# A change to a kernel

A Trainium2 kernel in raw Bass. Each change is traced through the code before it is run; then its result is given, and at the end why.

## The inputs

The reference program's inputs, by name, type and shape:

~~~text
x: float32 [3125, 16]
src: int32 [103125]
dst: int32 [103125]
edge_attr_16: float32 [103125, 16]
edge_attr_6: float32 [103125, 6]
edge_type_8: int32 [103125]
L0_gnn_W1: float32 [16, 48]
L0_gnn_b1: float32 [48]
L0_gnn_W2: float32 [48, 32]
L0_gnn_b2: float32 [32]
L0_gnn_Wfc: float32 [32, 16]
L0_gnn_bfc: float32 [16]
L1_gnn_kW1: float32 [6, 128]
L1_gnn_kb1: float32 [128]
L1_gnn_kW2: float32 [128, 128]
L1_gnn_kb2: float32 [128]
L1_gnn_kW3: float32 [128, 256]
L1_gnn_kb3: float32 [256]
L1_gnn_root_W: float32 [4, 16, 16]
L1_gnn_root_b: float32 [4, 16]
L2_gnn_W1: float32 [8, 16, 32]
L2_gnn_root1: float32 [16, 32]
L2_gnn_b1: float32 [32]
L2_gnn_W2: float32 [8, 32, 16]
L2_gnn_root2: float32 [32, 16]
L2_gnn_b2: float32 [16]
L3_gnn_W_msg: float32 [16, 256]
L3_gnn_b_msg: float32 [256]
L3_gnn_W_attn: float32 [16, 256]
L3_gnn_b_attn: float32 [256]
~~~

## The kernel

This version passes the check below. Parts that the changes do not touch are left out, as marked.

~~~python
from contextlib import ExitStack
import concourse.bass as bass
from concourse import mybir
F32 = mybir.dt.float32
F16 = mybir.dt.float16
BF16 = mybir.dt.bfloat16
I32 = mybir.dt.int32
ALU = mybir.AluOpType
ACT = mybir.ActivationFunctionType
AX_X = mybir.AxisListType.X
P = 128
N, E, LAT = 3125, 103125, 16
NP, NT = 125, 25
COLS = -(-E // P)
CH = 26
NCH = COLS // CH
# ... lines 17 to 24 left out
J3 = 13
N3 = COLS // J3
CC = 256
STAGES = [("gcn1", 16, "plain"), ("gcn2", 32, "plain")] + [(f"nnconv{i}", 16, "mlp") for i in range(DEPTH)] \
    + [("rgcn1", 32, "weighted"), ("rgcn2", 16, "weighted")]
NEAR, FAR = 5, 5
BLOCK = NEAR * P
PICK = {"gcn1": (10, 2), "gcn2": (12, 4)}
PICK.update({f"nnconv{i}": (8, 2) for i in range(DEPTH)})
MAXPICK = max(m for m, _ in PICK.values())
assert BLOCK * FAR >= N
assert NP * NT == N and NCH * CH == COLS and N3 * J3 == COLS and NCH % 2 == 1
# ... lines 37 to 45 left out
def over_chunks3(eng, body):
    body(0, 0)
    body(1, 1)
    with eng.Fori(1, N3 // 2 - 1) as turn:
        body(turn * 2, 0)
        body(turn * 2 + 1, 1)
    body(N3 - 2, 0)
    body(N3 - 1, 1)
# ... lines 54 to 65 left out
def known(k):
    return isinstance(k, int)
def half(k):
    return k // 2
def build(nc, x, src, srcT, dst, ends, etype, eaT, efT, W1, b1, W2, b2, Wfc, bfc, kW1, kb1, kW2, kb2, kW3, kb3,
          rootW, rootb, RW1, Rroot1, Rb1, RW2, Rroot2, Rb2, Wm, bm, Wa, ba, out, upto=9):
    with ExitStack() as ctx:
        def sb(name, shape, dt=F32):
            return ctx.enter_context(nc.sbuf_tensor(name, shape, dt))
        def sem(name):
            return ctx.enter_context(nc.semaphore(name))
        def dram(name, shape, dt=F32):
            return nc.dram_tensor(name, shape, dt, kind="Internal").ap()
        table16 = dram("table16", [N, 16])
        table32 = dram("table32", [N, 32])
        rel32 = dram("rel32", [N * REL, 32])
        rel16 = dram("rel16", [N * REL, 16])
        sums16 = dram("sums16", [P * COLS, 16])
        sums32 = dram("sums32", [P * COLS, 32])
        dst_rows = dram("dst_rows", [P, COLS])
        end_index = dram("end_index", [P, COLS], I32)
        neg_flags = dram("neg_flags", [P, COLS])
        attn_table = dram("attn_table", [N, 3 * CC])
        pick_index = dram("pick_index", [COLS * P], F16)
        h2_dram = dram("h2_dram", [KD, COLS * P])
        rel_index = dram("rel_index", [P, COLS], I32)
        tables = [table16, table32] + [table16] * DEPTH + [rel32, rel16]
# ... lines 93 to 99 stand in the diff
        deg = sb("deg", [NP, NT])
        dinv = sb("dinv", [NP, NT])
        inv_deg = sb("inv_deg", [NP, NT])
        X = sb("X", [NP, NT, 16])
        nodes = sb("nodes", [NP, NT, 16])
        pace = sb("pace", [1, 2])
        chain = sb("chain", [P, P])
        fix_index = sb("fix_index", [P, 1], I32)
        end_of = sb("end_of", [P, 2, J3], I32)
        W1s = sb("W1s", [16, 48]); W2s = sb("W2s", [48, 32]); Wfcs = sb("Wfcs", [32, 16])
        b1s = sb("b1s", [NP, 48]); b2s = sb("b2s", [NP, 32]); bfcs = sb("bfcs", [NP, 16])
        kW1s = sb("kW1s", [6, KD]); kW2s = sb("kW2s", [KD, KD]); kW3s = sb("kW3s", [KD, CC])
        kb1s = sb("kb1s", [KD, 1]); kb2s = sb("kb2s", [KD, 1])
        kb3s = sb("kb3s", [1, CC]); kb3p = sb("kb3p", [1, 3, CC], BF16); kb3r = sb("kb3r", [1, 2, CC])
        kb3w = sb("kb3w", [3, 2, CC], BF16)
        ones3 = sb("ones3", [3, P], BF16)
        rootWs = sb("rootWs", [16, DEPTH, 16]); rootbs = sb("rootbs", [NP, DEPTH, 16])
        RW1s = sb("RW1s", [16, REL, 32]); Rroot1s = sb("Rroot1s", [16, 32]); Rb1s = sb("Rb1s", [NP, 32])
        RW2s = sb("RW2s", [32, REL, 16]); Rroot2s = sb("Rroot2s", [32, 16]); Rb2s = sb("Rb2s", [NP, 16])
        index = sb("index", [P, 2, CH], I32)
        ARENA = 40700
# ... lines 121 to 127 stand in the diff
            for d in shape:
                n *= d
            full = n
            if dt in (BF16, F16):
# ... lines 132 to 138 stand in the diff
            if len(shape) == 2:
                v = v.rearrange("p (a b) -> p a b", a=shape[0])
            if len(shape) == 3:
                v = v.rearrange("p (a b c) -> p a b c", a=shape[0], b=shape[1])
            return v
        rows = [[carve(P, CH, 32) for _ in range(2)] for _ in range(1)][0]
        scan_in = carve(P, 32, CH + 1)
        scan_flag = carve(P, 32, CH + 1)
        scan_out = carve(P, 32, CH + 1)
        scanned_rows = [carve(P, CH, 32) for _ in range(2)]
        h1s = [carve(KD, 2 * P) for _ in range(H_RING)]
        shared = at[0]
        ysb = carve(NP, NT, CC)
        at[0] = shared
        h2s = [carve(KD, CH * P) for _ in range(2)]
        hot = [carve(P, NEAR, MAXPICK * P, dt=BF16) for _ in range(2)]
        table_f = carve(P, FAR * NEAR, 32)
        table_r = carve(P, FAR * NEAR, 32)
        table_p = [carve(P, FAR * NEAR, 32, dt=BF16) for _ in range(3)]
        pick_in = [carve(P, MAXPICK * P, dt=F16) for _ in range(2)]
        kept = [carve(P, 480) for _ in range(2)]
        feat = carve(NP, NT, 48)
        shared = at[0]
        prod = [carve(P, 2, CC) for _ in range(2)]
        agg = carve(NP, NT, 32)
        tmp = carve(NP, NT, 48)
        featT = carve(48, N)
        far_off = [carve(P, MAXPICK * P, dt=BF16) for _ in range(2)]
        rest_ = at[0]
        at[0] = shared
        eaTs = [carve(6, CH * P) for _ in range(2)]
        at[0] = rest_
        stat = sb("stat", [NP, 4, NT]); stat3 = sb("stat3", [1, 1])
        at[0] = 0
# ... lines 173 to 177 left out
        relf = [carve(P, COLS) for _ in range(REL)]
        relsum = [carve(P, COLS) for _ in range(REL)]
# ... lines 180 to 186 left out
        iota_n = carve(P, N + 1, dt=I32)
        node_row = carve(P, N + 1)
        edge_rows = [carve(NP, COLS) for _ in range(2)]
        hits = carve(NP, COLS); hits_n = carve(P, N + 1)
        small = carve(P, 64)
        firstrow_i = carve(P, P, dt=I32); lastrow_i = carve(P, P, dt=I32)
        firstrow = carve(P, P); lastrow = carve(P, P)
        iota_c = carve(P, P, dt=I32); colno = carve(P, P)
        intake = carve(P, P); intake2 = carve(P, P)
        nexti = carve(P, 1, dt=I32)
        part_i = carve(P, 1, dt=I32)
        want_i = carve(NP, NT + 1, dt=I32); want = carve(NP, NT + 1)
        rowno_f = carve(NP, NT + 1); rowno = carve(NP, NT + 1, dt=I32)
        lower = carve(NP, NT + 1)
        lastf = carve(P, 2, REL)
        inout = carve(P, 2, REL)
        nodeq = carve(NP, NT); nodeq2 = carve(NP, NT); nodeq3 = carve(NP, NT)
# ... lines 204 to 213 stand in the diff
        efTs = [carve(17, J3 * P) for _ in range(2)]
        zeros = carve(NP, 3 * CC)
        neg_in = [carve(P, J3) for _ in range(2)]
        Wcat = carve(17, 2, CC)
        at[0] = 0
        lastT = carve(P, 3, 2 * P)
        chainT = carve(P, 2 * P); peakT = carve(P, 2 * P); decT = carve(P, 2 * P); riseT = carve(P, 2 * P)
        denT = carve(P, 2 * P); numT = carve(P, 2 * P)
        shiftT = carve(P, 3, 2 * (P + 1))
        cin = carve(P, 3, CC); own = carve(P, 3 * CC); both = carve(P, 3 * CC)
        ea_ = carve(P, CC); eb_ = carve(P, CC)
        assert at[0] <= 2 * CC * (J3 + 1)
        at[0] = AFTER_PEAK
        node_att = carve(NP, NT, 2 * CC)
        nohas = carve(NP, NT)
        at[0] = 2 * CC * (J3 + 1) * 2
        summed = carve(NP, NT, 16); summed2 = carve(NP, NT, 16)
        colfirst, collast, nextfirst, spanval, partno, ones1, spaneq, spanneg = (small[:, i:i + 1] for i in range(8))
        ps = ctx.enter_context(nc.psum_tensor("ps", [P, 8, 512], F32))
# ... lines 233 to 238 left out
        paced = sem("paced")
# ... lines 240 to 263 left out
        hot_made = sem("hot_made"); picked = sem("picked"); masked = sem("masked"); kept_rows = sem("kept_rows")
        h2_stored = [sem(f"h2_stored{s}") for s in range(2)]; h2_loaded = [sem(f"h2_loaded{s}") for s in range(2)]
        pre_dma = sem("pre_dma"); pre_gather = [sem("pre_gather0"), sem("pre_gather1")]
        nexti_cleared = sem("nexti_cleared"); kb3_split = sem("kb3_split"); dstf_made = sem("dstf_made")
        relidx_made = sem("relidx_made"); rowno_made = sem("rowno_made"); below_made = sem("below_made")
        ends_counted = sem("ends_counted")
        pre_pe = sem("pre_pe"); pre_pe2 = sem("pre_pe2"); pre_pool = sem("pre_pool")
        out_done = sem("out_done")
        L3_loaded = [sem(f"L3_loaded{s}") for s in range(2)]
        end_loaded = [sem(f"end_loaded{s}") for s in range(2)]
        zeroed = sem("zeroed"); zeros_made = sem("zeros_made"); Wcat_loaded = sem("Wcat_loaded")
        x_gathered = [sem(f"x_gathered{s}") for s in range(2)]
# ... lines 276 to 283 stand in the diff
        tail_gather = sem("tail_gather"); tail_scatter = sem("tail_scatter"); tail_ready = sem("tail_ready")
        shift_made = sem("shift_made"); own_cleared = sem("own_cleared"); fixed = sem("fixed")
        endidx_made = sem("endidx_made"); negf_made = sem("negf_made")
        DENSE = [(16, [(W1s[:, :], 48, 2)]), (48, [(W2s[:, :], 32, 2)]), (32, [(Wfcs[:, :], 16, 2)])] \
            + [(16, [(rootWs[:, i, :], 16, 7)]) for i in range(DEPTH)] \
            + [(16, [(Rroot1s[:, :], 32, 4)]), (32, [(Rroot2s[:, :], 16, 4)])]
        REL_W = {7: (RW1s[:, :, :].rearrange("p r c -> p (r c)"), 256), 8: (RW2s[:, :, :].rearrange("p r c -> p (r c)"), 128)}
        GROUP = 4
        NG = -(-NT // GROUP)
        def dense_out(bank, width, t):
            per = 512 // width
            return ps[0:NP, bank + t // per, (t % per) * width:(t % per + 1) * width]
        def dense_all(bank, width):
            per = 512 // width
            for t0 in range(0, NT, per):
                n = min(per, NT - t0)
                yield t0, n, ps[0:NP, bank + t0 // per, 0:n * width].rearrange("p (t c) -> p t c", c=width)
# ... lines 301 to 334 left out
        def _(sp):
            for to, frm in LOADS:
                sp.dma_start(to, frm).then_inc(loaded, 16)
# ... lines 338 to 354 left out
            for st, (name, C, kind) in enumerate(STAGES[:upto]):
                sums = sums16 if C == 16 else sums32
                sums_v = sums.rearrange("(p k u) c -> p k (u c)", k=NCH, u=CH)
# ... lines 358 to 370 left out
                m, _ = PICK.get(name, (0, 0))
                D = CH - m
                if m:
                    sp.wait_ge(table_written, 16 * (st + 1))
                    full = N // P
# ... lines 376 to 378 left out
                    sp.dma_start(tf[0:N - full * P, full, :], tables[st][full * P:N, :]).then_inc(table_back, 16)
# ... lines 380 to 387 left out
                def body(k, s):
                    if not isinstance(k, int) or k >= 2:
                        sp.wait_ge(gathered[s], half(k) * (16 * D) + gb[s])
                    elif st:
                        sp.wait_ge(gathered[s], gb[s])
                    sp.dma_start(index[:, s, :], idx_v[:, k, :]).then_inc(index_loaded[s], 16)
                    more = m and (not known(k) or k + 1 < NCH)
                    if more and (not known(k) or st or k >= 1):
                        sp.wait_ge(hot_made, k * NEAR + NEAR * NCH * st)
                    if st == 0 and (not known(k) or k >= 2):
                        sp.wait_ge(h1_ready, k * PAIRS - PAIRS)
                    if kind == "mlp":
                        if not known(k) or k >= 2:
# ... lines 401 to 428 left out
            for half_, (w, b) in enumerate(((Wa, ba), (Wm, bm))):
                sp.dma_start(Wcat[0:16, half_, :], w).then_inc(Wcat_loaded, 16)
                sp.dma_start(Wcat[16:17, half_, :], b.rearrange("(a n) -> a n", a=1)).then_inc(Wcat_loaded, 16)
            sp.wait_ge(zeros_made, 1)
            for t in range(NT):
                sp.dma_start(attn_table[t * NP:(t + 1) * NP, :], zeros).then_inc(zeroed, 16)
            src3 = src.rearrange("p (k u) -> p k u", u=J3)
            end3 = end_index.rearrange("p (k u) -> p k u", u=J3)
            neg3 = neg_flags.rearrange("p (k u) -> p k u", u=J3)
            ef3 = efT.rearrange("c (k n) -> c k n", k=N3)
            def load_end(k, s):
                if not known(k) or k >= 2:
                    sp.wait_ge(scattered, k * (16 * J3) - 16 * J3)
                sp.dma_start(end_of[:, s, :], end3[:, k, :]).then_inc(end_loaded[s], 16)
            def load3(k, s):
# ... lines 444 to 452 stand in the diff
                sp.dma_start(efTs[s], ef3[:, k, :]).then_inc(L3_loaded[s], 16)
                if not known(k) or k >= 1:
                    load_end(k - 1, 1 - s)
            over_chunks3(sp, load3)
            load_end(N3 - 1, 1)
            sp.wait_ge(tail_scatter, 16)
            sp.dma_start(node_att, attn_table.rearrange("(p t) c -> p t c", t=NT)[:, :, CC:3 * CC]).then_inc(tail_dma, 16)
            sp.wait_ge(out_done, 1)
            sp.dma_start(out.rearrange("(p t) c -> p t c", t=NT), X[:, :, :]).then_inc(tail_dma, 16)
            sp.wait_ge(tail_dma, 32)
        @block.gpsimd
        def _(pool):
            nc.gpsimd.iota(iota_n, [[1, N + 1]], base=0, channel_multiplier=0).then_inc(pre_pool, 1)
# ... lines 466 to 478 left out
            for st, (name, C, kind) in enumerate(STAGES[:upto]):
                ib = [16 * (HALF + 1) * st, 16 * HALF * st]
                pool.wait_ge(table_written, 16 * (st + 1))
                def body(k, s):
                    pool.wait_ge(index_loaded[s], half(k) * 16 + (ib[s] + 16))
# ... lines 484 to 489 left out
                    if not isinstance(k, int):
                        pool.wait_ge(paced, k + (1 + (NCH - 5) * st - 2))
                        nc.gpsimd.tensor_tensor(pace[0:1, 0:1], pace[0:1, 1:2], pace[0:1, 1:2], ALU.add).then_inc(paced, 1)
                    for u in range(CH - PICK.get(name, (0, 0))[0]):
                        r = rows[s].rearrange("p a b -> p (a b)")
                        nc.gpsimd.indirect_dma_start(r[:, u * C:(u + 1) * C], None, tables[st],
                                                     bass.IndirectOffsetOnAxis(index[:, s, u:u + 1], 0))\
# ... lines 497 to 502 left out
                    pool.wait_ge(h1_ready, NCH * PAIRS)
                for t in range(NT):
                    nc.gpsimd.indirect_dma_start(aggf[:, t * C:(t + 1) * C], None, sums16 if C == 16 else sums32,
                                                 bass.IndirectOffsetOnAxis(last_edge[:, t:t + 1], 0)).then_inc(agg_gathered, 16)
            pool.wait_ge(table_written, 16 * 9)
            paced0 = 1 + (NCH - 5) * len(STAGES)
            def gather3(k, s):
                for u in range(J3):
                    nc.gpsimd.indirect_dma_start(xrows[s][:, u * 16:(u + 1) * 16], None, table16,
                                                 bass.IndirectOffsetOnAxis(index[:, s, u:u + 1], 0)).then_inc(x_gathered[s], 16)
            def scatter3(s):
                for u in range(J3):
                    nc.gpsimd.indirect_dma_start(attn_table, bass.IndirectOffsetOnAxis(end_of[:, s, u:u + 1], 0),
# ... lines 516 to 543 stand in the diff
            scatter3(1)
            pool.wait_ge(scattered, 16 * J3 * N3)
            pool.wait_ge(own_cleared, 1)
            nc.gpsimd.indirect_dma_start(own, None, attn_table, bass.IndirectOffsetOnAxis(fix_index[:, :], 0),
                                         bounds_check=N - 1, oob_is_err=False).then_inc(tail_gather, 16)
            pool.wait_ge(fixed, 1)
            nc.gpsimd.indirect_dma_start(attn_table, bass.IndirectOffsetOnAxis(fix_index[:, :], 0), both, None,
                                         bounds_check=N - 1, oob_is_err=False).then_inc(tail_scatter, 16)
        @block.scalar
        def _(act):
            def dense_copies(d):
                cin = DENSE[d][0]
                for g in range(NG):
# ... lines 557 to 560 left out
                    nc.scalar.activation(featT[0:cin, g * GROUP * NP:g * GROUP * NP + n], ps[0:cin, g % 2, 0:n],
# ... lines 562 to 566 left out
            def hots(st, k, s):
# ... lines 568 to 570 left out
                act.wait_ge(pick_loaded[s], half(k) * 16 + (16 * ((HALF + 1) if s == 0 else HALF) * st + 16))
                act.wait_ge(picked, (k * groups + (gb_ - groups)) if not known(k) or k >= 2 else gb_)
                for near in range(NEAR + 1):
                    if near < NEAR:
                        act.wait_ge(hot_made, k * NEAR + (NEAR * NCH * st + max(near - 1, 0)))
                        nc.scalar.activation(far_off[near % 2][:, 0:m * P], pick_in[s][:, 0:m * P], ACT.Abs,
                                             bias=neg_lanes[:, near:near + 1]).then_inc(off_made, 1)
                    if near:
                        act.wait_ge(off_made, k * NEAR + (NEAR * NCH * (st - 2) + near))
                        nc.scalar.activation(hot[s][:, near - 1, 0:m * P], far_off[(near - 1) % 2][:, 0:m * P], ACT.Relu,
                                             bias=1.0, scale=-1.0).then_inc(hot_made, 1)
            def make_h1(q, s, i):
# ... lines 583 to 585 left out
                if not known(q) or q >= b:
                    act.wait_ge(h2_ready, q + (1 - b))
                nc.scalar.activation(h1s[slot], ps[:, H1_BANKS[slot], 0:2 * P], ACT.Gelu_apprx_tanh, bias=kb1s[:, 0:1])\
                    .then_inc(h1_made, 1)
            def make_h2(q, s, i):
                act.wait_ge(h2_ready, q + 1)
                slot, place = ring(H_RING, s, i), (i % PAIRS) * 2 * P
                nc.scalar.activation(h2s[s if i >= 0 else 1 - s][:, place:place + 2 * P], ps[:, H2_BANKS[slot], 0:2 * P],
                                     ACT.Gelu_apprx_tanh, bias=kb2s[:, 0:1]).then_inc(h2_made, 1)
# ... lines 595 to 597 left out
            def mlp(k, s):
                for i in range(PAIRS):
                    q = k * PAIRS + i
                    make_h1(q, s, i)
                    if not (known(k) and q < 2):
                        make_h2(k * PAIRS + (i - 2), s, i - 2)
                    if i == 1 and (not known(k) or k >= 1):
                        store_h2(k - 1, 1 - s)
                    if i == 1 and (not known(k) or k >= 2):
                        act.wait_ge(h2_stored[s], half(k) * 16)
# ... lines 608 to 615 left out
            for d in range(DEPTH):
# ... lines 617 to 620 left out
                def chunk(k, s):
                    if not known(k) or k + 2 < NCH:
# ... lines 623 to 626 left out
                    act.wait_ge(stored[s], half(k) * 16 + 16 * ((HALF + 1) if s == 0 else HALF) * st)
                    nc.scalar.activation(o, so[:, :, 1:CH + 1].rearrange("p c u -> p u c"), ACT.Copy).then_inc(rows_scanned, 1)
                act.wait_ge(lanes_made, 1)
                hots(st, 0, 0)
                hots(st, 1, 1)
                over_chunks(act, chunk)
                act.wait_ge(to_gelu, d + 1)
                nc.scalar.activation(nodes[:, :, :], tmp[:, :, 0:16], ACT.Gelu_apprx_tanh).then_inc(gelu_done, 1)
            sqrt(3)
            for n, d in enumerate((7, 8)):
                if upto <= 6 + n:
                    return
                dense_copies(d)
                w = REL_W[d][1]
                for t in range(NT):
                    act.wait_ge(y_ready, NT * n + t + 1)
# ... lines 643 to 674 stand in the diff
            nc.scalar.activation(decT, decT, ACT.Exp).then_inc(tail_act, 1)
            act.wait_ge(tail_dve, 3)
            nc.scalar.activation(ea_, ea_, ACT.Exp).then_inc(tail_act, 1)
            act.wait_ge(tail_dve, 4)
            nc.scalar.activation(eb_, eb_, ACT.Exp).then_inc(tail_act, 1)
            sqrt(5)
        @block.tensor
        def _(pe):
            pe.wait_ge(loaded, 16 * len(LOADS))
            pe.wait_ge(pre_pool, 5)
            pe.wait_ge(below_made, 1)
            for t in range(NT + 1):
                m = nc.tensor.matmul(ps[0:NP, 6, t:t + 1], hits_n[:, t:t + NT * (NP - 1) + 1:NT], ones1, start=True, stop=True)
            m.then_inc(pre_pe, 1)
            pe.wait_ge(ends_counted, 1)
            nc.tensor.matmul(ps[:, 7, 0:REL], intake, lastf[:, 0, :], start=True, stop=True)
            nc.tensor.matmul(ps[:, 7, REL:2 * REL], intake2, lastf[:, 1, :], start=True, stop=True).then_inc(pre_pe, 1)
            def dense(d):
# ... lines 693 to 695 left out
                for g in range(NG):
                    if NG * d + g >= 2:
                        pe.wait_ge(featT_ready, NG * d + g - 1)
                    for j in range(min(GROUP, NT - g * GROUP)):
                        m = nc.tensor.transpose(ps[0:cin, g % 2, j * NP:(j + 1) * NP],
# ... lines 701 to 708 left out
                if d in REL_W:
                    n = d - 7
                    W, width = REL_W[d]
                    for t in range(NT):
                        if NT * n + t >= 2:
                            pe.wait_ge(y_taken, NT * n + t - 1)
                        nc.tensor.matmul(ps[0:NP, 2 + t % 2, 0:width], featT[0:cin, t * NP:(t + 1) * NP], W,
                                         start=True, stop=True).then_inc(y_ready, 1)
            def picks(st, k, s):
# ... lines 718 to 720 left out
                def tile(g, per, bank, t):
                    def go():
                        if g == 0 and t == 0:
                            pe.wait_ge(hot_made, k * NEAR + (NEAR * NCH * st + NEAR))
                        if t == 0:
                            before = groups_before(st) + g + 1 - groups
                            if not known(k) or k * groups + before > 0:
                                pe.wait_ge(masked, k * groups + before)
                        to = ps[:, bank, t * FAR * C:(t + 1) * FAR * C]
                        c = g * per + t
                        for near in range(NEAR):
                            for q in range(3):
                                part = table_p[q].rearrange("p a b -> p (a b)")[:, 0:FAR * NEAR * C]\
                                    .rearrange("p (n x) -> p n x", n=NEAR)
                                mm = nc.tensor.matmul(to, hot[s][:, near, c * P:(c + 1) * P], part[:, near, :],
# ... lines 736 to 747 left out
            def span_sums(st, C):
                pe.wait_ge(rows_scanned, NCH * (st + 1))
                last = scanned_rows[0].rearrange("p a b -> p (a b)")[:, (CH - 1) * C:CH * C]
                for t in range(NT):
                    m = nc.tensor.matmul(dense_out(span_bank(C), C, t), spans[:, t:t + NT * (NP - 1) + 1:NT], last,
                                         start=True, stop=True)
                m.then_inc(spans_summed, 1)
            for st, (name, C, kind) in enumerate(STAGES[:upto]):
                if kind == "mlp":
# ... lines 757 to 759 left out
                    def third(q, b, s, i):
                        before = ago(W_RING, s, i)
                        if not known(q) or q0 + q >= before:
                            pe.wait_ge(prod_done, q + (q0 + 1 - before))
                        nc.tensor.matmul(ps[:, b, :], ones3[:, :], kb3w[:, :, :].rearrange("p a b -> p (a b)"),
                                         start=True, stop=False, skip_group_check=True)
                        for j in range(2):
                            m = nc.tensor.matmul(ps[:, b, j * CC:(j + 1) * CC], h2s[s][:, (2 * i + j) * P:(2 * i + j + 1) * P], kW3s[:, :],
# ... lines 768 to 770 left out
                    def body(k, s):
                        lb = [16 * (HALF + 1) * d, 16 * HALF * d]
                        pe.wait_ge(h2_loaded[s], half(k) * 16 + (lb[s] + 16))
                        tiles = picks(st, k + 1, 1 - s) if not known(k) or k + 1 < NCH else []
# ... lines 775 to 779 left out
                if st == 0:
                    start_picks(st)
                    def first(q, s, i):
                        b = ago(H_RING, s, i)
                        if not known(q) or q >= b:
                            pe.wait_ge(h1_made, q + (1 - b))
                        nc.tensor.matmul(ps[:, H1_BANKS[ring(H_RING, s, i)], 0:2 * P], kW1s[:, :],
                                         eaTs[s][:, i * 2 * P:(i + 1) * 2 * P], start=True, stop=True).then_inc(h1_ready, 1)
                    def second(q, s, i):
                        slot, b = ring(H_RING, s, i), ago(H_RING, s, i)
                        pe.wait_ge(h1_made, q + 1)
                        if not known(q) or q >= b:
                            pe.wait_ge(h2_made, q + (1 - b))
                        nc.tensor.matmul(ps[:, H2_BANKS[slot], 0:2 * P], kW2s[:, :], h1s[slot], start=True, stop=True)\
                            .then_inc(h2_ready, 1)
                    def body0(k, s):
                        pe.wait_ge(ea_loaded[s], half(k) * 16 + 16)
                        tiles = picks(0, k + 1, 1 - s) if not known(k) or k + 1 < NCH else []
                        for i in range(PAIRS):
# ... lines 799 to 802 left out
                            if not (known(k) and q < 2):
# ... lines 804 to 807 left out
                if st == 1:
                    start_picks(st)
                    def body1(k, s):
                        if not known(k) or k + 1 < NCH:
                            for tile in picks(1, k + 1, 1 - s):
                                tile()
                    over_chunks(pe, body1)
                if kind == "weighted":
                    dense(st + 1)
                span_sums(st, C)
                if st == 0:
                    dense(0)
                    dense(1)
                if st == 1:
# ... lines 822 to 830 stand in the diff
                        pe.wait_ge(scored, k * J3 + (u - back_ + 1))
                    nc.tensor.matmul(ps[:, u % RING, :], efTs[s][:, u * P:(u + 1) * P],
                                     Wcat.rearrange("p a b -> p (a b)"), start=True, stop=True).then_inc(wa_ready, 1)
            over_chunks3(pe, body3)
            pe.wait_ge(num_done, N3)
            pe.wait_ge(scored, N3 * J3)
# ... lines 837 to 843 stand in the diff
                    m = nc.tensor.transpose(ps[:, 1 + q, h * P:(h + 1) * P], st_, ident[:, :])
            m.then_inc(tail_pe, 1)
            pe.wait_ge(shift_made, 1)
            for q in range(3):
                for h in range(2):
                    m = nc.tensor.transpose(ps[:, 3 + q, h * P:(h + 1) * P], shiftT[:, q, h * (P + 1):h * (P + 1) + P], ident[:, :])
            m.then_inc(tail_pe, 1)
        @block.vector
        def _(dve):
            v = nc.vector
            n_made = [0]
            def step(ins):
                ins.then_inc(made, 1)
                n_made[0] += 1
                dve.wait_ge(made, n_made[0])
            v.memset(nexti, -1).then_inc(nexti_cleared, 1)
            v.memset(pace[:, :], 0.0).then_inc(paced, 1)
# ... lines 861 to 864 left out
            step(v.tensor_tensor(kb3r[:, 0, :], kb3s[:, :], kb3p[:, 0, :], ALU.subtract))
            step(v.tensor_copy(kb3p[:, 1, :], kb3r[:, 0, :]))
            step(v.tensor_tensor(kb3r[:, 1, :], kb3r[:, 0, :], kb3p[:, 1, :], ALU.subtract))
# ... lines 868 to 893 left out
            step(v.tensor_copy(rowno_f, ps[0:NP, 6, 0:NT + 1]))
# ... lines 895 to 903 left out
            step(v.tensor_tensor(deg[:, :], lower[:, 1:NT + 1], lower[:, 0:NT], ALU.subtract))
# ... lines 905 to 919 left out
            step(v.tensor_scalar(spans[:, :], node_row[:, 0:N], spanneg, None, ALU.is_equal))
# ... lines 921 to 964 left out
            step(v.tensor_copy(inout.rearrange("p a b -> p (a b)"), ps[:, 7, 0:2 * REL]))
# ... lines 966 to 985 left out
            def layernorm(y, square=None):
                sq = tmp[:, :, 32:48] if square is None else square
                step(v.tensor_reduce(stat[:, 0, :], y, AX_X, ALU.add))
                step(v.tensor_scalar(stat[:, 0, :], stat[:, 0, :], 1.0 / 16, None, ALU.mult))
                step(v.tensor_tensor(y, y, over_t(stat[:, 0, :], 16), ALU.subtract))
# ... lines 991 to 1004 left out
            def add_dense(d, y, bank, width, other=None):
                dve.wait_ge(dense_done, d + 1)
                for t0, n, piece in dense_all(bank, width):
                    step(v.tensor_tensor(y[:, t0:t0 + n, :], (y if other is None else other)[:, t0:t0 + n, :], piece, ALU.add))
            def edge_sums(st, C, kind):
# ... lines 1010 to 1020 left out
                def make_hot(k, s):
                    if kind == "mlp":
                        return
                    dve.wait_ge(pick_loaded[s], half(k) * 16 + (16 * ((HALF + 1) if s == 0 else HALF) * st + 16))
                    if not known(k) or k >= 2 or st:
                        dve.wait_ge(picked, k * groups + (groups_before(st) - (groups if (not known(k) or k >= 2) else k * groups)))
# ... lines 1027 to 1029 left out
                def keep(k, s):
# ... lines 1031 to 1033 left out
                    for g, c0, per, bank in pick_groups(st):
                        dve.wait_ge(picked, k * groups + (gb_ + g + 1))
                        kk = kept[g % 2][:, 0:per * FAR * C]
                        if not known(k) or k * groups + gb_ + g >= 2:
                            dve.wait_ge(kept_rows, k * groups + (gb_ + g - 1))
                        v.tensor_tensor(kk.rearrange("p (u f c) -> p u f c", u=per, f=FAR),
                                        ps[:, bank, 0:per * FAR * C].rearrange("p (u f c) -> p u f c", u=per, f=FAR),
# ... lines 1041 to 1045 left out
                if m:
# ... lines 1047 to 1060 left out
                    def rest(q, frm):
                        for near in range(NEAR):
                            step(v.tensor_tensor(tr[:, near], frm[:, near], tp[q][:, near], ALU.subtract))
# ... lines 1064 to 1072 left out
                def body(k, s):
# ... lines 1074 to 1080 left out
                    if kind == "mlp":
                        dve.wait_ge(gathered[s], half(k) * (16 * D) + (gb[s] + 16 * D))
                        if m:
                            dve.wait_ge(kept_rows, k * groups + (groups_before(st) + groups))
                        for i in range(PAIRS + 1):
                            b = (PAIRS * s + i) % 2
                            if i < PAIRS:
# ... lines 1088 to 1091 left out
                                v.tensor_tensor(prod[b].rearrange("p t (i o) -> p t i o", i=16),
                                                ps[:, W_BANKS[ring(W_RING, s, i)], :].rearrange("p (t i o) -> p t i o", t=2, i=16),
# ... lines 1094 to 1102 left out
                    else:
                        dve.wait_ge(gathered[s], half(k) * (16 * D) + (gb[s] + 16 * D))
                        if m:
                            dve.wait_ge(kept_rows, k * groups + (groups_before(st) + groups))
                        to = sin3[:, :, 1:CH + 1].rearrange("p c u -> p u c")
                        if kind == "weighted":
                            w = weight[:, :].rearrange("p (k u) -> p k u", u=CH)[:, k, :]
                            v.tensor_tensor(to, r, w.unsqueeze(2).broadcast_to([P, CH, C]), ALU.mult).then_inc(rows_taken, 1)
                        else:
                            v.tensor_copy(to, r).then_inc(rows_taken, 1)
# ... lines 1113 to 1123 left out
                    if not isinstance(k, int) or k >= 2 or st:
                        dve.wait_ge(stored[s], half(k) * 16 + sb0)
                    v.tensor_copy(o, sout3[:, :, 1:CH + 1].rearrange("p c u -> p u c")).then_inc(rows_scanned, 1)
                def chunk(k, s):
                    if m and (not known(k) or k + 2 < NCH):
                        make_hot(k + 2, s)
                    body(k, s)
                    if m and (not known(k) or k + 1 < NCH):
# ... lines 1132 to 1168 left out
            for d in range(DEPTH):
# ... lines 1170 to 1181 left out
                v.tensor_tensor(tmp[:, :, 0:16], a, ps[0:NP, 7, 0:NT * 16].rearrange("p (t c) -> p t c", c=16),
# ... lines 1183 to 1191 left out
                edge_sums(6, 32, "weighted")
                a = finish_sums(6, 32)
                step(v.tensor_tensor(a, a, over_c(Rb1s[:, :], NT, 32), ALU.add))
                add_dense(7, a, 4, 32)
                dve.wait_ge(table_written, 16 * 7)
                step(v.tensor_scalar(feat[:, :, 0:32], a, 0.0, None, ALU.max))
                v.memset(stat[:, 1, :], 0.0).then_inc(table_ready, 1)
                v.memset(stat[:, 2, :], 0.0).then_inc(feat_ready, 1)
            if upto > 7:
                edge_sums(7, 16, "weighted")
                a = finish_sums(7, 16)
                step(v.tensor_tensor(a, a, over_c(Rb2s[:, :], NT, 16), ALU.add))
                add_dense(8, a, 4, 16)
# ... lines 1205 to 1216 stand in the diff
            step(v.memset(zeros, 0.0))
            v.memset(stat[:, 0, :], 0.0).then_inc(zeros_made, 1)
            v.memset(stat[:, 1, :], 0.0).then_inc(tail_ready, 1)
            v.memset(stat[:, 2, :], 0.0).then_inc(table_ready, 1)
            def score(k, s):
                dve.wait_ge(x_gathered[s], half(k) * (16 * J3) + 16 * J3)
                if not known(k) or k >= 2:
                    dve.wait_ge(rows_made, k * 3 - 3)
                for u in range(J3):
# ... lines 1226 to 1250 stand in the diff
                dve.wait_ge(decay_exp, k + 1)
                v.tensor_tensor_scan(scores[s][:, 0, :], decay, scores[s][:, 0, :], 0.0, ALU.mult, ALU.add).then_inc(den_done, 1)
                v.tensor_tensor_scan(scores[s][:, 1, :], decay, scores[s][:, 1, :], 0.0, ALU.mult, ALU.add).then_inc(num_done, 1)
                dve.wait_ge(den_done, k + 1)
# ... lines 1255 to 1260 stand in the diff
                step(v.tensor_copy(lastT[:, q, :], ps[:, q, 0:2 * P]))
            step(v.tensor_copy(chainT.rearrange("p (a b) -> p a b", a=2), chain[:, :].unsqueeze(1).broadcast_to([P, 2, P])))
            step(v.tensor_tensor_scan(peakT, chainT, lastT[:, 0, :], 0.0, ALU.add, ALU.max))
            v.tensor_tensor(riseT, lastT[:, 0, :], peakT, ALU.subtract).then_inc(tail_dve, 1)
            step(v.memset(decT, -BIG))
            cT, kT, xT = (a.rearrange("p (a b) -> p a b", a=2) for a in (chainT, peakT, decT))
            step(v.tensor_tensor(xT[:, :, 1:P], cT[:, :, 1:P], kT[:, :, 0:P - 1], ALU.add))
            v.tensor_tensor(xT[:, :, 1:P], xT[:, :, 1:P], kT[:, :, 1:P], ALU.subtract).then_inc(tail_dve, 1)
            dve.wait_ge(tail_act, 2)
            step(v.tensor_tensor(denT, lastT[:, 1, :], riseT, ALU.mult))
            step(v.tensor_tensor(numT, lastT[:, 2, :], riseT, ALU.mult))
            step(v.tensor_tensor_scan(lastT[:, 1, :], decT, denT, 0.0, ALU.mult, ALU.add))
            step(v.tensor_tensor_scan(lastT[:, 2, :], decT, numT, 0.0, ALU.mult, ALU.add))
            step(v.memset(shiftT, 0.0))
            for q, a in enumerate((peakT, lastT[:, 1, :], lastT[:, 2, :])):
# ... lines 1276 to 1281 left out
            for q in range(3):
                step(v.tensor_copy(cin[:, q, :], ps[:, 3 + q, 0:2 * P]))
            step(v.tensor_tensor(both[:, 0:CC], own[:, 0:CC], cin[:, 0, :], ALU.max))
            v.tensor_tensor(ea_, own[:, 0:CC], both[:, 0:CC], ALU.subtract).then_inc(tail_dve, 1)
            v.tensor_tensor(eb_, cin[:, 0, :], both[:, 0:CC], ALU.subtract).then_inc(tail_dve, 1)
            dve.wait_ge(tail_act, 4)
            for q in (1, 2):
                o_ = own[:, q * CC:(q + 1) * CC]
                step(v.tensor_tensor(o_, o_, ea_, ALU.mult))
                step(v.tensor_tensor(cin[:, q, :], cin[:, q, :], eb_, ALU.mult))
                step(v.tensor_tensor(both[:, q * CC:(q + 1) * CC], o_, cin[:, q, :], ALU.add))
# ... lines 1293 to 1295 left out
            den, num = node_att[:, :, 0:CC], node_att[:, :, CC:2 * CC]
            step(v.tensor_tensor(den, den, over_t(nohas, CC), ALU.add))
# ... lines 1298 to 1307 left out
def kernel(**inputs):
# ... lines 1309 to 1316 left out
    a["src"], a["dst"], a["edge_type_8"] = edges(a["src"], 0), edges(a["dst"], N), edges(a["edge_type_8"], 0)
# ... lines 1318 to 1328 left out
    out = nc.dram_tensor("out_0", (N, LAT), F32, kind="ExternalOutput").ap()
# ... lines 1330 to 1332 left out
~~~

## The check

Each version is built for the chip and then run in the instruction-level simulator with its race detector on. The run must end, and the outputs must be finite and agree with the reference within bounds. A version can fail by a data race, a semaphore race, a deadlock, NaN or inf, wrong values, a read of memory that it has not written, or a refusal by the build. The simulator fills memory that was never written with NaN and refuses most reads of bytes that still belong to an earlier tile. The race detector takes semaphore waits and drains, with what follows from them, as order. Queue order serves between TensorE's matmuls and transposes, except in the row-tile case below; on another engine it does not order a compute instruction's write after an earlier compute instruction's read, whatever the distance. It also counts as data races, when nothing orders them, two engines on one PSUM bank and 32-partition quadrant, reads included; two matmuls from different row tiles of one tiling mode into one bank and quadrant; and two Pool instructions in which different Q7 cores both read or both write the same 16 partitions, the cores being counted from each operand's start partition. A wait on an engine's compute instruction covers its earlier compute instructions. Most reads of SBUF or PSUM bytes last written under another tensor's name are refused, padding included.

## Change 1, to the kernel above

~~~diff
--- before.py
+++ after.py
@@ -93,7 +93,6 @@
         indices = [src] * (2 + DEPTH) + [rel_index] * 2
         notstart = sb("notstart", [P, COLS])
         weight = sb("weight", [P, COLS])
-        spans = sb("spans", [P, N])
         ident = sb("ident", [P, P])
         last_edge = sb("last_edge", [NP, NT], I32)
         has = sb("has", [NP, NT])
@@ -121,7 +120,9 @@
         pick_mask = sb("pick_mask", [P, COLS, FAR], BF16)
         neg_lanes = sb("neg_lanes", [P, NEAR])
         lanes = sb("lanes", [P, NEAR])
-        arena = sb("arena", [P, ARENA])
+        arena = sb("arena", [P, ARENA + N])
+        spans = arena[:, ARENA:ARENA + N]
+        limit = [ARENA]
         at = [0]
         def carve(parts, *shape, dt=F32):
             n = 1
@@ -132,7 +133,7 @@
                 n = (n + 1) // 2
             v = arena[0:parts, at[0]:at[0] + n]
             at[0] += n
-            assert at[0] <= ARENA, at[0]
+            assert at[0] <= limit[0], at[0]
             if dt != F32:
                 v = v.bitcast(dt)
                 v = v[:, 0:full]
@@ -204,10 +205,11 @@
         endf = carve(P, COLS); endi = carve(P, COLS, dt=I32); negf = carve(P, COLS)
         prevlast_row = carve(P, P); wholerow = carve(P, P)
         at[0] = 0
+        limit[0] = ARENA + N
         scores = [carve(P, 2, CC * (J3 + 1)) for _ in range(2)]
         decay = carve(P, CC * (J3 + 1))
         attn_neg = carve(P, CC * (J3 + 1))
-        peak = carve(P, CC * (J3 + 1))
+        peak = [carve(P, CC * (J3 + 1)) for _ in range(2)]
         AFTER_PEAK = at[0]
         end_rows = carve(P, J3, 3 * CC)
         xrows = [carve(P, J3 * 16) for _ in range(2)]
@@ -276,8 +278,9 @@
         scattered = sem("scattered")
         wa_ready = sem("wa_ready"); scored = sem("scored")
         neg_made = sem("neg_made"); peaked = sem("peaked"); carries = sem("carries")
-        risen = sem("risen"); risen_exp = sem("risen_exp")
-        decay_begun = sem("decay_begun"); decayed = sem("decayed"); decay_exp = sem("decay_exp")
+        found = sem("found"); risen = sem("risen"); clipped = sem("clipped")
+        risen_exp = sem("risen_exp"); decay_exp = sem("decay_exp")
+        index3_loaded = [sem(f"index3_loaded{s}") for s in range(2)]
         weighted_msg = sem("weighted_msg"); den_done = sem("den_done"); num_done = sem("num_done")
         rows_made = sem("rows_made")
         tail_pe = sem("tail_pe"); tail_dve = sem("tail_dve"); tail_act = sem("tail_act"); tail_dma = sem("tail_dma")
@@ -444,9 +447,9 @@
                 before = not known(k) or k >= 2
                 if before:
                     sp.wait_ge(x_gathered[s], half(k) * (16 * J3))
-                sp.dma_start(index[:, s, 0:J3], src3[:, k, :]).then_inc(L3_loaded[s], 16)
+                sp.dma_start(index[:, s, 0:J3], src3[:, k, :]).then_inc(index3_loaded[s], 16)
                 if before:
-                    sp.wait_ge(neg_made, k - 1)
+                    sp.wait_ge(found, k * J3 - J3)
                 sp.dma_start(neg_in[s], neg3[:, k, :]).then_inc(L3_loaded[s], 16)
                 if before:
                     sp.wait_ge(wa_ready, k * J3 - J3)
@@ -516,28 +519,24 @@
                                                  end_rows[:, u, :], None, bounds_check=N - 1, oob_is_err=False)\
                         .then_inc(scattered, 16)
             for k in range(2):
-                pool.wait_ge(L3_loaded[k], 48)
+                pool.wait_ge(index3_loaded[k], 16)
                 gather3(k, k)
             pool.wait_ge(zeroed, 16 * NT)
             def body3(k, s):
-                pool.wait_ge(peaked, k + 1)
-                if not known(k) or k >= 1:
-                    pool.wait_ge(num_done, k)
-                d3, n3, p3 = (a.rearrange("p (c u) -> p c u", u=J3 + 1) for a in (decay, attn_neg, peak))
-                nc.gpsimd.tensor_tensor(d3[:, :, 1:J3 + 1], p3[:, :, 0:J3], n3[:, :, 1:J3 + 1], ALU.add).then_inc(decay_begun, 1)
+                if not known(k) or k + 2 < N3:
+                    pool.wait_ge(scored, k * J3 + J3)
+                    pool.wait_ge(index3_loaded[s], half(k) * 16 + 32)
+                    if not known(k):
+                        pool.wait_ge(paced, k * 2 + (paced0 - 4))
+                        nc.gpsimd.tensor_tensor(pace[0:1, 0:1], pace[0:1, 1:2], pace[0:1, 1:2], ALU.add).then_inc(paced, 1)
+                    gather3(k + 2, s)
                 if not known(k) or k >= 1:
                     pool.wait_ge(end_loaded[1 - s], half(k + 1) * 16)
                     pool.wait_ge(rows_made, k * 3)
-                if not known(k) or k + 2 < N3:
-                    pool.wait_ge(scored, k * J3 + J3)
-                    pool.wait_ge(L3_loaded[s], half(k) * 48 + 96)
-                if not known(k):
-                    pool.wait_ge(paced, k + (paced0 - 2))
-                    nc.gpsimd.tensor_tensor(pace[0:1, 0:1], pace[0:1, 1:2], pace[0:1, 1:2], ALU.add).then_inc(paced, 1)
-                if not known(k) or k >= 1:
+                    if not known(k):
+                        pool.wait_ge(paced, k * 2 + (paced0 - 3))
+                        nc.gpsimd.tensor_tensor(pace[0:1, 0:1], pace[0:1, 1:2], pace[0:1, 1:2], ALU.add).then_inc(paced, 1)
                     scatter3(1 - s)
-                if not known(k) or k + 2 < N3:
-                    gather3(k + 2, s)
             over_chunks3(pool, body3)
             pool.wait_ge(end_loaded[1], 16 * (N3 // 2))
             pool.wait_ge(rows_made, 3 * N3)
@@ -643,32 +642,42 @@
                     nc.scalar.activation(ysb[:, t, 0:w], ps[0:NP, 2 + t % 2, 0:w], ACT.Copy).then_inc(y_taken, 1)
             sqrt(4)
             n3 = attn_neg.rearrange("p (c u) -> p c u", u=J3 + 1)
-            p3 = peak.rearrange("p (c u) -> p c u", u=J3 + 1)
+            p3 = [a.rearrange("p (c u) -> p c u", u=J3 + 1) for a in peak]
             d3 = decay.rearrange("p (c u) -> p c u", u=J3 + 1)
+            e3 = [scores[s][:, 0, :].rearrange("p (c u) -> p c u", u=J3 + 1) for s in range(2)]
+            t3 = [scores[s][:, 1, :].rearrange("p (c u) -> p c u", u=J3 + 1) for s in range(2)]
             def make_neg(k, s):
-                act.wait_ge(L3_loaded[s], half(k) * 48 + 48)
+                act.wait_ge(L3_loaded[s], half(k) * 32 + 32)
                 nc.scalar.activation(n3[:, :, 1:J3 + 1], neg_in[s].unsqueeze(1).broadcast_to([P, CC, J3]), ACT.Copy)\
                     .then_inc(neg_made, 1)
-            def body3(k, s):
-                e3 = scores[s][:, 0, :].rearrange("p (c u) -> p c u", u=J3 + 1)
-                t3 = scores[s][:, 1, :].rearrange("p (c u) -> p c u", u=J3 + 1)
-                act.wait_ge(risen, k + 1)
-                nc.scalar.activation(e3[:, :, 1:J3 + 1], e3[:, :, 1:J3 + 1], ACT.Exp).then_inc(risen_exp, 1)
-                if not known(k) or k + 1 < N3:
-                    act.wait_ge(decay_begun, k + 1)
-                    make_neg(k + 1, 1 - s)
-                act.wait_ge(decayed, k + 1)
-                nc.scalar.activation(d3[:, :, 1:J3 + 1], d3[:, :, 1:J3 + 1], ACT.Exp).then_inc(decay_exp, 1)
-                if not known(k) or k >= 1:
-                    act.wait_ge(scattered, k * (16 * J3))
-                for n, (a, ready, count) in enumerate(((p3, None, 0), (e3, den_done, 1), (t3, num_done, 1))):
-                    if ready is not None:
-                        act.wait_ge(ready, k + 1)
+            def rows_out(k, s):
+                for n, (a, ready) in enumerate(((p3[s], peaked), (e3[s], den_done), (t3[s], num_done))):
+                    act.wait_ge(ready, k + 1)
+                    if n == 0 and (not known(k) or k >= 1):
+                        act.wait_ge(scattered, k * (16 * J3))
                     nc.scalar.activation(end_rows[:, :, n * CC:(n + 1) * CC],
                                          a[:, :, 1:J3 + 1].rearrange("p c u -> p u c"), ACT.Copy).then_inc(rows_made, 1)
+            def body3(k, s):
+                act.wait_ge(peaked, k + 1)
+                act.wait_ge(neg_made, k + 1)
+                for u in range(J3):
+                    nc.scalar.activation(n3[:, :, u + 1:u + 2], p3[s][:, :, u:u + 1], ACT.Identity,
+                                         bias=neg_in[s][:, u:u + 1]).then_inc(found, 1)
+                if not known(k) or k >= 1:
+                    rows_out(k - 1, 1 - s)
+                act.wait_ge(risen, k + 1)
+                nc.scalar.activation(d3[:, :, 1:J3 + 1], e3[s][:, :, 1:J3 + 1], ACT.Relu).then_inc(clipped, 1)
+                act.wait_ge(clipped, k * 2 + 1)
+                nc.scalar.activation(e3[s][:, :, 1:J3 + 1], e3[s][:, :, 1:J3 + 1], ACT.Relu, scale=-1.0).then_inc(clipped, 1)
+                if not known(k) or k + 1 < N3:
+                    make_neg(k + 1, 1 - s)
+                act.wait_ge(clipped, k * 2 + 2)
+                nc.scalar.activation(e3[s][:, :, 1:J3 + 1], e3[s][:, :, 1:J3 + 1], ACT.Exp, scale=-1.0).then_inc(risen_exp, 1)
+                nc.scalar.activation(d3[:, :, 1:J3 + 1], d3[:, :, 1:J3 + 1], ACT.Exp, scale=-1.0).then_inc(decay_exp, 1)
             act.wait_ge(zeros_made, 1)
             make_neg(0, 0)
             over_chunks3(act, body3)
+            rows_out(N3 - 1, 1)
             act.wait_ge(tail_dve, 1)
             nc.scalar.activation(riseT, riseT, ACT.Exp).then_inc(tail_act, 1)
             act.wait_ge(tail_dve, 2)
@@ -822,9 +831,9 @@
                     dense(2)
             pe.wait_ge(Wcat_loaded, 64)
             pe.wait_ge(tail_ready, 1)
-            RING = 7
+            RING = 8
             def body3(k, s):
-                pe.wait_ge(L3_loaded[s], half(k) * 48 + 48)
+                pe.wait_ge(L3_loaded[s], half(k) * 32 + 32)
                 for u in range(J3):
                     back_ = RING if u >= RING else (RING - 1 if u < J3 - RING else J3)
                     if not known(k) or k * J3 + u - back_ >= 0:
@@ -837,7 +846,7 @@
             u = J3 + 1
             pe.wait_ge(peaked, N3)
             for h in range(2):
-                pk = peak.rearrange("p (c u) -> p c u", u=u)[:, h * P:(h + 1) * P, J3]
+                pk = peak[1].rearrange("p (c u) -> p c u", u=u)[:, h * P:(h + 1) * P, J3]
                 nc.tensor.transpose(ps[:, 0, h * P:(h + 1) * P], pk, ident[:, :])
                 for q in range(2):
                     st_ = scores[1][:, q, :].rearrange("p (c u) -> p c u", u=u)[:, h * P:(h + 1) * P, J3]
@@ -1205,12 +1214,13 @@
                 step(v.tensor_tensor(tmp[:, :, 0:16], a, X[:, :, :], ALU.add))
                 layernorm(tmp[:, :, 0:16])
             U = J3 + 1
-            n3, p3, d3 = (a.rearrange("p (c u) -> p c u", u=U) for a in (attn_neg, peak, decay))
+            n3, d3 = (a.rearrange("p (c u) -> p c u", u=U) for a in (attn_neg, decay))
+            p3 = [a.rearrange("p (c u) -> p c u", u=U) for a in peak]
             e3 = [scores[s][:, 0, :].rearrange("p (c u) -> p c u", u=U) for s in range(2)]
             t3 = [scores[s][:, 1, :].rearrange("p (c u) -> p c u", u=U) for s in range(2)]
             step(v.memset(n3[:, :, 0:1], -BIG))
             step(v.memset(d3[:, :, 0:1], 0.0))
-            step(v.memset(p3[:, :, J3:U], 0.0))
+            step(v.memset(p3[1][:, :, J3:U], 0.0))
             step(v.memset(e3[1][:, :, J3:U], 0.0))
             step(v.memset(t3[1][:, :, J3:U], 0.0))
             step(v.tensor_copy(nodes[:, :, :], X[:, :, :]))
@@ -1226,25 +1236,25 @@
                     dve.wait_ge(wa_ready, k * J3 + (u + 1))
                     to = scores[s].rearrange("p a (i o u) -> p a i o u", i=16, o=16)[:, :, :, :, u + 1]
                     x_ = xrows[s][:, u * 16:(u + 1) * 16].unsqueeze(1).unsqueeze(3).broadcast_to([P, 2, 16, 16])
-                    v.tensor_tensor(to, ps[:, u % 7, :].rearrange("p (a i o) -> p a i o", a=2, i=16), x_,
+                    v.tensor_tensor(to, ps[:, u % 8, :].rearrange("p (a i o) -> p a i o", a=2, i=16), x_,
                                     ALU.mult).then_inc(scored, 1)
             def attend(k, s):
-                v.tensor_copy(e3[s][:, :, 0:1], p3[:, :, J3:U]).then_inc(carries, 1)
-                v.tensor_copy(t3[s][:, :, 0:1], t3[1 - s][:, :, J3:U]).then_inc(carries, 1)
-                dve.wait_ge(carries, k * 3 + 2)
+                v.tensor_copy(e3[s][:, :, 0:1], p3[1 - s][:, :, J3:U]).then_inc(carries, 1)
+                dve.wait_ge(carries, k * 3 + 1)
                 dve.wait_ge(scored, k * J3 + J3)
                 dve.wait_ge(neg_made, k + 1)
+                v.tensor_tensor_scan(peak[s], attn_neg, scores[s][:, 0, :], 0.0, ALU.add, ALU.max).then_inc(peaked, 1)
                 if not known(k) or k >= 1:
-                    dve.wait_ge(rows_made, k * 3 - 2)
-                v.tensor_tensor_scan(peak, attn_neg, scores[s][:, 0, :], 0.0, ALU.add, ALU.max).then_inc(peaked, 1)
+                    sums(k - 1, 1 - s)
                 dve.wait_ge(peaked, k + 1)
                 v.tensor_copy(e3[s][:, :, 0:1], e3[1 - s][:, :, J3:U]).then_inc(carries, 1)
-                v.tensor_tensor(e3[s][:, :, 1:U], e3[s][:, :, 1:U], p3[:, :, 1:U], ALU.subtract).then_inc(risen, 1)
+                v.tensor_copy(t3[s][:, :, 0:1], t3[1 - s][:, :, J3:U]).then_inc(carries, 1)
+                dve.wait_ge(found, k * J3 + J3)
+                v.tensor_tensor(e3[s][:, :, 1:U], e3[s][:, :, 1:U], n3[:, :, 1:U], ALU.subtract).then_inc(risen, 1)
                 dve.wait_ge(carries, k * 3 + 3)
                 if not known(k) or k + 1 < N3:
                     score(k + 1, 1 - s)
-                dve.wait_ge(decay_begun, k + 1)
-                v.tensor_tensor(d3[:, :, 1:U], d3[:, :, 1:U], p3[:, :, 1:U], ALU.subtract).then_inc(decayed, 1)
+            def sums(k, s):
                 dve.wait_ge(risen_exp, k + 1)
                 v.tensor_tensor(t3[s][:, :, 1:U], t3[s][:, :, 1:U], e3[s][:, :, 1:U], ALU.mult).then_inc(weighted_msg, 1)
                 dve.wait_ge(weighted_msg, k + 1)
@@ -1255,6 +1265,7 @@
                 dve.wait_ge(num_done, k + 1)
             score(0, 0)
             over_chunks3(dve, attend)
+            sums(N3 - 1, 1)
             dve.wait_ge(rows_made, 3 * N3)
             dve.wait_ge(tail_pe, 1)
             for q in range(3):
~~~

### Trace

1. The hunks in order.
- `spans` stops being its own tensor and becomes `arena[:, ARENA:ARENA+N]`; `carve` checks `limit[0]`.
- The attention section raises `limit[0]` to ARENA+N, and `peak` becomes two buffers.
- Semaphores: `decay_begun` and `decayed` go; `found`, `clipped` and `index3_loaded[2]` come.
- SP load3: index has its own semaphore, and the `neg_in` reload waits on `found`.
- Pool body3: the decay add is gone, gather comes before scatter, and there are two paced adds per middle chunk.
- ACT: `rows_out` lags a chunk, and Identity, Relu and Exp chains are added.
- PE: `RING` goes from 7 to 8, and the `L3_loaded` counts become 32 per chunk.
- PE tail reads `peak[1]`.
- DVE: setup memsets change, `score` reads bank `u % 8`, and `attend` is split with `sums` lagging.

2. Space. COLS is 806, N3 is 62, and one CC*(J3+1) buffer is 3584 words. scores 14336, decay 17920, attn_neg 21504, peak 28672, end_rows 38656, xrows 39072, efTs 42400, zeros 43168, neg_in 43194, Wcat 43706. The limit is 43825, so it fits. The SBUF total is unchanged, since 3125 words move from one tensor to another. node_att ends at 28672+12800 = 41472, also inside.

3. Is anything written over `spans` before its last read, in stage 7's `span_sums`? The words from 40700 up are shared with part of efTs, zeros, neg_in and Wcat. zeros is written by DVE after `finish_sums(7, 16)`. efTs and neg_in come after `sp.wait_ge(zeros_made, 1)`. The Wcat DMAs stand before that wait. Pool's `pool.wait_ge(table_written, 16 * 9)` needs a ninth table write. No printed queue line after the Wcat loads issues it, and DVE's last `table_ready` follows `finish_sums(7)`, so it should lie in SP's lines 401 to 428 with its wait. Those lines are left out, so this is not used as a finding.

4. SP and Pool counts. index3_loaded[s] reaches 16 per chunk of that parity. For chunk k+2 Pool waits `half(k) * 16 + 32`; at k=2 that is 48, the third even load, chunk 4, which is right. `L3_loaded` now carries neg and efTs, 32 per chunk, and ACT and PE wait `half(k) * 32 + 32`. Paced at k=2: `k * 2 + (paced0 - 4)` is paced0, then paced0+1 for the second add; at k=3 paced0+2. Each add waits for the previous one. These close.

5. Could the reordered gather and scatter form a cycle? Pool body k gathers chunk k+2 after scored (k+1)*13 and the index load, which needs only gather k on SP plus `load_end(k)` waiting scattered (k-1)*208. Those scatters belong to Pool bodies up to k-1. ACT `rows_out(k-1)` waits scattered (k-1)*208, likewise done before. DVE `sums(k-1)` waits for Exps that ACT issued in its body k-1. No cycle appears.

6. ACT and DVE hazards around `n3` and `d3`. The `found` writes to n3 wait `peaked` k+1, so the scan has read n3. DVE waits `found` for all 13 before subtracting. `make_neg(k+1)` follows `risen` k+1, so n3 has been read. The Relu into d3 also follows `risen` k+1, which DVE issues after `sums(k-1)`, whose scans end with `num_done`. `peak[s]` is rewritten only after score(k) waited rows_made `k * 3 - 3`, which covers `rows_out(k-2)`. These close.

7. Identity with `bias=neg_in[s][:, u:u + 1]` is a [P, 1] pointer operand, which the Trainium skill's ScalarE page allows. neg_in was loaded under the arena name, and `neg_made` covers that load. Its reload waits found k*13-13, that is, through chunk k-2, its previous user. Closed.

8. The arithmetic: e = score - (previous peak + neg). Exp of -relu(-e) gives exp(min(e,0)), and exp(-relu(e)) gives the decay. This agrees with a running max. Closed.

9. The PSUM ring. PE writes `ps[:, u % RING, :]` with u restarting at 0 in every chunk of 13; DVE reads `ps[:, u % 8, :]`. Per chunk the banks are 0,1,2,3,4,5,6,7,0,1,2,3,4.

The wait uses `back_ = RING if u >= RING else (RING - 1 if u < J3 - RING else J3)`.
- u=8..12: back 8, the same bank in the same chunk. Right.
- u=5..7: back 13, the same u in the previous chunk. Right.
- u=0..4: the bank's last user is u+8 of the previous chunk, which is 13-8 = 5 tiles back. The code gives RING-1 = 7.

With the old RING of 7 the distance was 13-7 = 6 = RING-1, so the expression was right there and is wrong at 8.

10. Real numbers at k=1, u=0. The condition 13+0-7 >= 0 holds, and PE waits `scored` >= 13+(0-7+1) = 7, so DVE has scored tiles 0 to 6. Bank 0 was last written by tile 8 (chunk 0, u=8), whose DVE read is increment 9. PE may overwrite bank 0 while, or before, DVE reads it for tile 8. For u=1 the wait is 8, against a need of 10. A middle trip k=30, u=4 waits 390-2 = 388, against a need of 390.

11. Does another wait order it? PE's only other wait in chunk 1 is `L3_loaded[1]` >= 32, and in load3(1, 1) `before` is false, so those loads need no score. For later chunks `found` reaches only chunk k-2 and `wa_ready` is PE's own count; neither covers chunk k-1's tiles 8 to 12. PE's earlier wait at tile 12 is scored >= 5, lower still. DVE's wait `wa_ready` >= 9 for tile 8 orders its read after PE's tile-8 write only, not before the tile-13 write. The access is unordered.

12. The suspicion of step 9 stands. The Trainium skill's PSUM page says that TensorE and VectorE on one bank and quadrant at once raise a collision, and the matmul would also overwrite unread data. The detector judges by waits, so the missing order shows whichever engine is quicker.

13. Weighing. The ring distance is a fault already in the second chunk, at its first matmul, before any output exists. Overwritten scores would be a consequence, met later at the comparison. The Wcat load over `spans` rests on lines left out and ranks lower; it too would be a race. No deadlock or build refusal was found. The forecast is a data race between the PE matmul into banks 0 to 4 and the DVE score reads.

Verdict before the run: it fails with a data race (chance of passing: 3 in 100).

### Result

The version failed with a data race.

~~~text
PsumBankConflict: PSUM bank conflict (core 0): PE WRITE(ps) and the earlier DVE READ(ps) both use PSUM bank 0, partitions 0-31, and nothing orders them: the earlier instruction is DVE instruction #5879 and engine PE is only synchronized with DVE instructions through #5877.
Prior Instruction I-22799 : DVE TensorTensor wait:S[wa_ready]>=9 out=[dt.float32@arena_set+9:[[43825, 128], [14, 512]]] in=[dt.float32@ps_set:[[4096, 128], [1, 512]], dt.float32@arena_set+38784:[[43825, 128], [0, 2], [1, 16], [0, 16]]] op=AluOpType.mult  update:S[scored]++1
Current Instruction I-17447 :  PE Matmult wait:S[scored]>=7 out=[dt.float32@ps_set:[[4096, 128], [1, 512]]] in=[dt.float32@arena_set+43194:[[43825, 17], [1, 512]], dt.float32@arena_set+40736:[[43825, 17], [1, 128]]] start_tensor_calc=True stop_tensor_calc=True tile_size=(32, 128) tile_position=(0, 0)  update:S[wa_ready]++1
~~~

## Trying a fix

Steps 9 to 11 found this: the PE write with `scored` >= 7 meets the DVE bank 0 read of `wa_ready` >= 9, increment 9. The repair must supply distance `J3 - RING` for `u < J3 - RING`; this keeps the eight-bank ring.

~~~diff
--- before.py
+++ after.py
@@ -836,5 +836,5 @@
                 pe.wait_ge(L3_loaded[s], half(k) * 32 + 32)
                 for u in range(J3):
-                    back_ = RING if u >= RING else (RING - 1 if u < J3 - RING else J3)
+                    back_ = RING if u >= RING else (J3 - RING if u < J3 - RING else J3)
                     if not known(k) or k * J3 + u - back_ >= 0:
                         pe.wait_ge(scored, k * J3 + (u - back_ + 1))
~~~

For u = 0 to 4 the distance becomes 5, so at k = 1 the waits are 9 to 13, exactly the reads of tiles 8 to 12. Those need only earlier matmuls, so no cycle arises, and chunk 0 gains no wait. Bank 7's earlier users precede `tail_ready`. What remains is a later fault hidden by the first; the Wcat load over `spans` likely stands behind the ninth table write. A pass is likely. Chance of passing: 87 in 100.

The patched version passed the check.

The pass confirms the new distance for the check; the patched version was not run on a chip. The patch cures the fault: each wait names the bank's last reader, and all eight banks stay in use. The forecast's "Those need only earlier matmuls" is false: `score` also waits for `x_gathered` and, from k = 2, `rows_made`; neither needs the waiting matmul. Its `spans` and bank 7 remarks rest partly on left-out lines.

## Why change 1 failed

The rule, in the check's text and the Trainium skill's PSUM page, is that two engines may not touch one bank and quadrant unordered. In the original kernel the same line kept it: with `RING = 7` the distance 13-7 = 6 equals `RING - 1`. A chip can be harmed too: the page describes an unarbitrated collision with wrong reads, and the code lets PE overwrite a tile before it is read (not run).

The trace in hindsight. The forecast was right, and steps 9 and 10 decided it. Step 2's offsets agree with the message: 38656+128 = 38784, `efTs[1]` at 40736, `Wcat` at 43194.

Step 5 is false in "needs only gather k on SP plus `load_end(k)`": SP's `load3(k + 1)` also waits, in the middle chunks, for `found` >= 13k and `wa_ready` >= 13k before the index load of chunk k+2. Both need chunks through k-1 only, so its finding stands.

Step 3 rested on left-out lines. The patched version keeps that overlay of `Wcat` and `spans`, and its pass settles the doubt for the check.

To carry over. When a bank ring's depth changes and its slot index restarts each chunk, recompute the distance to the slot's previous user across the chunk boundary: here `J3 - RING`, which equalled `RING - 1` only at the old depth of 7.
